# A change to a kernel

A Trainium2 kernel in raw Bass. Each change is traced through the code before it is run; then its result is given, and at the end why.

## The inputs

From the reference program:

~~~python
kernel_name = 'mk_decoder_preln_d4_seqx_r8_71f38a'
~~~

The reference program's inputs, by name, type and shape:

~~~text
x: float32 [32, 64, 128]
ctx_1024: float32 [32, 64, 128]
fside_BxS2_0: float32 [32, 64]
mask_BxS2_ff1: float32 [32, 64]
L0_attn_W: float32 [128, 384]
L0_attn_b: float32 [384]
L0_xattn_ig_kernel: float32 [384, 4]
L0_xattn_ig_bias: float32 [4]
L0_xattn_fg_kernel: float32 [384, 4]
L0_xattn_fg_bias: float32 [4]
L0_xattn_outnorm_weight: float32 [4, 32]
L0_ffn_clip_x: float32 [1]
L0_ffn_clip_down: float32 [1]
L0_ffn_w_gate: float32 [352, 128]
L0_ffn_w_up: float32 [352, 128]
L0_ffn_w_down: float32 [128, 352]
L1_attn_Wq: float32 [128, 128]
L1_attn_bq: float32 [128]
L1_attn_Wk: float32 [128, 128]
L1_attn_bk: float32 [128]
L1_attn_Wv: float32 [128, 128]
L1_attn_bv: float32 [128]
L1_attn_Wo: float32 [128, 128]
L1_attn_bo: float32 [128]
L1_attn_gamma: float32 [16]
L1_xattn_Wq: float32 [128, 128]
L1_xattn_Wk: float32 [128, 32]
L1_xattn_Wv: float32 [128, 32]
L1_xattn_Wo: float32 [128, 128]
L1_xattn_time_bias_weight: float32 []
L1_ffn_ln1_w: float32 [128]
L1_ffn_ln1_b: float32 [128]
L1_ffn_ln2_w: float32 [128]
L1_ffn_ln2_b: float32 [128]
L1_ffn_conv_w: float32 [128, 1, 3]
L1_ffn_attn_w: float32 [128, 384]
L1_ffn_proj_w: float32 [128, 128]
L1_ffn_router_w: float32 [128, 4]
L1_ffn_expert_wv: float32 [4, 128, 1024]
L1_ffn_expert_proj: float32 [4, 512, 128]
L2_attn_W_qkv: float32 [128, 384]
L2_xattn_W: float32 [128, 256]
L2_xattn_b: float32 [128]
L2_ffn_centroids: float32 [8, 128]
L2_ffn_W1: float32 [8, 128, 512]
L2_ffn_b1: float32 [8, 512]
L2_ffn_W2: float32 [8, 512, 128]
L2_ffn_b2: float32 [8, 128]
L3_attn_W_in: float32 [3072, 128]
L3_attn_b_in: float32 [3072]
L3_attn_W_out: float32 [128, 1024]
L3_attn_b_out: float32 [128]
L3_xattn_W_v: float32 [128, 128]
L3_xattn_b_v: float32 [128]
L3_xattn_W_k: float32 [128, 128]
L3_xattn_b_k: float32 [128]
L3_xattn_W_q: float32 [128, 128]
L3_xattn_b_q: float32 [128]
L3_xattn_W_o: float32 [128, 128]
L3_xattn_b_o: float32 [128]
L3_ffn_gate_w: float32 [64, 128]
L3_ffn_gate_b: float32 [64]
L3_ffn_expert_w: float32 [64, 128, 128]
L3_ffn_expert_b: float32 [64, 128]
~~~

## The kernel

This version passes the check below. Parts that the changes do not touch are left out, as marked.

~~~python
from contextlib import ExitStack
from itertools import zip_longest
import numpy as np
import concourse.bass as bass
from concourse import mybir
from concourse.alu_op_type import AluOpType as ALU
ACT = mybir.ActivationFunctionType
F32 = mybir.dt.float32
BF16 = mybir.dt.bfloat16
I32 = mybir.dt.int32
AX = mybir.AxisListType.X
RMAX = bass.bass_isa.ReduceOp.max
NSEQ, SEQ, D = 32, 64, 128
A_GROUPS = 2
HALVES = 2
P = 128
TILES = NSEQ * SEQ // P
TPG = 4
E1, DFF1 = 4, 512
E2, DFF2 = 8, 512
E3 = 64
GROUPS = TILES // TPG
BPG = 2 * TPG
TOK = TPG * P
T2, B2, N2 = TPG // HALVES, BPG // HALVES, TOK // HALVES
# ... lines 26 to 32 left out
QUADS = -(-(NSEQ * SEQ // BLOCK + E3 - 1) // QUAD)
# ... lines 34 to 45 left out
       ("w3q", 1024), ("w3qs", 1024), ("w3k", 1024), ("w3ks", 1024), ("w3v", 1024), ("w3o", 1024),
       ("x3q", 128), ("x3k", 128), ("x3v", 128), ("x3o", 128), ("gate3", 64)]
VECS = [("b0q", 1), ("b0k", 1), ("b1q", 1), ("b1k", 1), ("ln1w", 1), ("ln1b", 1), ("ln2w", 1), ("ln2b", 1),
        ("conv", 3), ("b1g", 32), ("b3q", 8), ("b3qs", 8), ("b3k", 8), ("b3ks", 8), ("b3xq", 1), ("b3xk", 1),
        ("b0v", 128), ("gate0b", 8), ("onw", 128), ("b1v", 64), ("b1o", 128), ("gamma", 16), ("x2bias", 128),
        ("b3v", 512), ("b3o", 128), ("b3xv", 64), ("b3xo", 128), ("gate3b", 64),
        ("clip_x", 1), ("clip_down", 1), ("tbw", 1)]
STEP0 = {"l1x": 0, "l1f": 4, "l3a": 8, "l3x": 12}
D_STEPS, D_SHIFTS = 16, 12
GROUPED = ["l1a", "l1x", "l1f", "l3x"]
# ... lines 56 to 62 stand in the diff
        out[name] = (at, n)
        at += n
    return out, at
class Signal:
    def __init__(self, sem, per):
        self.sem, self.per, self.made = sem, per, 0
    def at(self, g, k):
        return g * self.per + (k + 1)
class Own:
    def __init__(self, eng, sig, g):
        self.eng, self.sig, self.g, self.last = eng, sig, g, None
    def did(self, ins, sig=None):
        sig = sig or self.sig
        ins.then_inc(sig.sem, 1)
        self.last = (sig, sig.made)
        sig.made += 1
        return ins
    def sync(self):
        sig, k = self.last
        self.eng.wait_ge(sig.sem, sig.at(self.g, k))
class Work:
    def __init__(self, T, xg, xn, xnT, ctxT, qT, kT, soft, probsT, v_tm, t_a, bigD, oraw, vbd0, stats, mv, rstd, veps, mlw,
                 small, peak):
        self.T = T
        self.xg, self.xn, self.xnT, self.ctxT, self.qT, self.kT = xg, xn, xnT, ctxT, qT, kT
        self.soft, self.probsT, self.v_tm, self.t_a = soft, probsT, v_tm, t_a
        self.bigD, self.oraw, self.vbd0, self.mlw = bigD, oraw, vbd0, mlw
        self.stats, self.mv, self.rstd, self.veps, self.small, self.peak = stats, mv, rstd, veps, small, peak
# ... lines 91 to 96 stand in the diff
        self.next, self.claims = 0, [None] * BANKS
        self.fill_no, self.read_no, self.slot, self.reader = {}, {}, {}, {}
        self.counts = {"act": 0, "dve": 0}
    def claim(self, pe, g, key, reader):
        while self.claims[self.next] is not None and self.claims[self.next] not in self.read_no:
            self.next = (self.next + 1) % BANKS
        before = self.claims[self.next]
        if before is not None:
            self.wait_read(pe, g, before)
        self.claims[self.next] = key
        self.slot[key] = self.next
        self.next = (self.next + 1) % BANKS
        self.reader[key] = reader
        return self.psum[:, self.slot[key], :]
# ... lines 111 to 117 left out
    def wait_read(self, eng, g, key):
        reader, k = self.read_no[key]
        eng.wait_ge(self.read[reader].sem, self.read[reader].at(g, k))
    def take(self, eng, g, key):
        eng.wait_ge(self.filled.sem, self.filled.at(g, self.fill_no[key]))
        return self.psum[:, self.slot[key], :]
    def done(self, own, key, ins):
        reader, k = self.read_no[key]
        sig = self.read[reader]
        assert sig.made == k, (key, sig.made, k)
        own.did(ins, sig)
def build(nc, io, out, stop=99):
# ... lines 130 to 133 left out
    with ExitStack() as ctx:
# ... lines 135 to 137 left out
        def sig(name, per):
            name = "_".join(str(n) for n in name) if isinstance(name, tuple) else name
            if name not in sems:
                sems[name] = Signal(ctx.enter_context(nc.semaphore(name)), per)
            assert sems[name].per == per, name
            return sems[name]
# ... lines 144 to 175 left out
        w2a_e = region_b[:, 0:4096].rearrange("p (e f) -> p e f", e=E2)
        w2b_e = region_b[:, 4096:8192].rearrange("p (e c o) -> p e c o", e=E2, c=4)
        qk3 = region_b[:, 0:4096].rearrange("p (k c t) -> p k c t", k=2, c=4)
        vbd3 = region_b[:, 4096:8192].rearrange("p (b c e d) -> p b c e d", b=BPG, c=4, e=2)
# ... lines 180 to 185 left out
        t_a = sb("t_a", [P, 3, TOK])
        t_b = sb("t_b", [P, 3, TOK])
        soft = sb("soft", [P, 4, TOK])
# ... lines 189 to 196 left out
        hpad = sb("hpad", [P, BPG, SEQ + 2])
        tbias = sb("tbias", [P, TILES, SEQ])
# ... lines 199 to 204 left out
        b2sb = sb("b2sb", [E2, D])
# ... lines 206 to 213 left out
        mx = sb("mx", [P, 4, 8])
# ... lines 215 to 224 left out
        bigD = t_b[:, 0:2, :].rearrange("p a t -> p (a t)").rearrange("p (j n) -> p j n", j=TPG)
        ranks = t_b[:, 0:2, :].rearrange("p a (t e) -> p (a t) e", e=E3)
        chosen = soft[:, 0:2, :].rearrange("p a (t e) -> p (a t) e", e=E3)
# ... lines 228 to 240 left out
        W0 = Work(TPG, xg=xg[:, :, :], xn=xn[:, :, :], xnT=xnT[:, :], ctxT=ctxT[:, :], qT=qT[:, :], kT=kT[:, :],
                  soft=soft[:, :, :], probsT=probsT[:, :, :], v_tm=v_tm, t_a=t_a[:, :, :], bigD=bigD, oraw=oraw,
                  vbd0=vbd0, stats=stats[:, :, :], mv=mv[:, :, :], rstd=rstd[:, :], veps=veps[:, :], mlw=mlw, small=small, peak=gm[:, 1:2])
        at = {"a": 2048, "b": BPG * 132, "c": 2048 + TPG * 132}
# ... lines 245 to 252 left out
        W1 = Work(TPG, xg=y_g, xn=in_tiles(room("a", 512)), soft=in_rows(room("a", 2048)), probsT=in_rows(room("a", 2048)),
                  t_a=in_rows(room("a", 1536)), xnT=room("b", TOK), ctxT=room("b", TOK), qT=room("b", TOK), kT=room("b", TOK),
# ... lines 255 to 260 left out
        def half(i):
            T, B, N = slice(T2 * i, T2 * i + T2), slice(B2 * i, B2 * i + B2), slice(N2 * i, N2 * i + N2)
            def tiles(ap):
                return ap.rearrange("p (j e) -> p j e", j=T2)
            W = Work(T2, xg=xg[:, T, :], xn=xn[:, T, :], xnT=xnT[:, N], ctxT=ctxT[:, N], qT=qT[:, N], kT=kT[:, N],
                     soft=soft[:, T, :], probsT=probsT[:, T, :], v_tm=tiles(mT[:, 0, N]), t_a=t_a[:, :, N], bigD=None, oraw=None,
                     vbd0=None, stats=stats[:, T, :], mv=mv[:, T, :], rstd=rstd[:, T], veps=veps[:, T], mlw=None,
                     small=small_of[i], peak=None)
            W.y_g, W.oT, W.t_b, W.mT, W.vbd, W.hpad = y_g[:, T, :], oT[:, N], t_b[:, :, N], mT[:, :, N], vbd[:, B], hpad[:, B, :]
            W.mx, W.rs, W.g4 = mx[:, T, :], rs[:, i, :], g4[:, T, :]
            W.g4b, W.g4c, W.onehot = tiles(qT[:, N2 * i:N2 * i + 128]), tiles(qT[:, N2 * i + 128:N2 * i + 256]), tiles(oT[:, N2 * i:N2 * i + 128])
            W.grouped4 = [t_b[:, 0, N], t_b[:, 1, N], t_b[:, 2, N], qT[:, N]]
            W.gT, W.o_tm = kT[0:E2, N], tiles(t_a[:, 2, N])
            W.acts, W.o3, W.oT3, W.qk3, W.vbd3 = acts[:, :, :, N], o3[:, T, :], oT3[:, :, N], qk3[:, :, :, N], vbd3[:, B]
            return W
        HALF = [half(i) for i in range(HALVES)]
# ... lines 277 to 281 left out
        def bc(ap, shape):
            return ap.to_broadcast(shape)
        S_, A_, B_, C_, D_ = (banks("setup", 9, 0, 9), banks("a", 27 * A_GROUPS, 17 * A_GROUPS, 10 * A_GROUPS), banks("b", 9, 5, 4),
                              banks("c", 1, 0, 1), banks("d", *D_BANKS))
# ... lines 286 to 290 left out
        def settle(eng):
            eng.nop(nofuse=True)
        def step3(W, odd):
            return W.soft[:, :, :].rearrange("p t (q e k) -> p t q e k", q=4, e=2)[:, :, :, odd, :]
# ... lines 295 to 297 left out
        def _(pe):
# ... lines 299 to 306 left out
            def seq(ap, b):
                return ap[:, SEQ * b:SEQ * b + SEQ]
# ... lines 309 to 331 left out
            for i in range(2):
                pe.wait_ge(sig("setup_diag", 2).sem, i + 1)
                full(S_, 0, ("ct_rows", i), C["blockones"], t_a[:, i, :], "dve")
                full(S_, 0, ("mask_rows", i), C["blockones"], t_b[:, i, :], "dve")
            for i, w in enumerate((wg_nat, wu_nat)):
# ... lines 337 to 348 left out
            S_.fill("wds_rows", mm(b[:, 0:P], C["ones"], t_a[:, 2, 0:P]))
            def single_head(B, g, t, wqkv, n_ln, xn_sig, probs, W):
# ... lines 351 to 363 left out
                turn(B, g, (t, "pT"), lambda j: W.soft[:, 0, P * j:P * j + P], T=W.T)
# ... lines 365 to 371 left out
            def program_a(g, s, W):
# ... lines 373 to 375 left out
                yield from single_head(A_, g, t, C["w0_qkv"], 0, XN, sig(("a_probs", s), 1), W)
# ... lines 377 to 405 left out
                def cT(j):
# ... lines 407 to 409 left out
                    for p in range(2):
                        ins = tr(b[:, P * p:P * p + P], W.soft[:, j, P * p:P * p + P])
# ... lines 412 to 424 left out
            with nc.tensor.Fori(0, GROUPS // A_GROUPS) as g:
                take_turns(*(program_a(g, s, WORK[s]) for s in range(A_GROUPS)))
            with nc.tensor.Fori(0, GROUPS) as g:
                def src(j):
                    if j == 0:
                        pe.wait_ge(sig("b_xq", 1).sem, sig("b_xq", 1).at(g, 0))
                    return t_a[:, 1, P * j:P * j + P]
# ... lines 432 to 437 left out
            with nc.tensor.Fori(0, GROUPS) as g:
                b = C_.claim(pe, g, "down", "dve")
# ... lines 440 to 444 left out
                C_.fill("down", ins)
# ... lines 446 to 451 left out
            def mix(g, t, W, i, pT):
# ... lines 453 to 455 left out
                b = psum[:, D_.slot[key], :]
# ... lines 457 to 475 left out
            def softmax_heads(g, t, s, W):
                def scores(i):
                    b = D_.claim(pe, g, (t, "s", i), "dve")
                    wait_grouped(g, (t, "q"), s, i)
                    for tt in range(2):
                        for e in range(2):
                            q = 2 * tt + e
                            ins = mm(b[64 * e:64 * e + 64, 256 * tt:256 * tt + 256], seq(W.grouped4[i], q),
                                     W.mT[:, :, SEQ * q:SEQ * q + SEQ])
                    D_.fill((t, "s", i), ins)
                def probs_turn(i):
                    b = D_.claim(pe, g, (t, "pT", i), "act")
                    EX = sig(("d_exp", s), D_STEPS)
                    pe.wait_ge(EX.sem, EX.at(g, STEP0[t[0]] + i))
                    for p in range(4):
                        ins = tr(b[:, P * p:P * p + P], W.soft[:, i % 2, P * p:P * p + P])
                    D_.fill((t, "pT", i), ins)
                for n in range(6):
                    if n < 4:
                        scores(n)
                    if 1 <= n < 5:
                        probs_turn(n - 1)
                    if n >= 2:
                        i = n - 2
                        D_.wait_read(pe, g, (t, "pT", i))
                        if i == 0:
                            D_.wait_read(pe, g, (t, "v"))
                        mix(g, t, W, i, lambda tt, p, e: W.probsT[:, i % 2, 256 * tt + P * p + 64 * e:256 * tt + P * p + 64 * e + 64])
                    yield
            def program_d(g, s, W):
# ... lines 506 to 571 left out
                def down(e, w):
# ... lines 573 to 630 left out
                D_.wait_read(pe, g, (("l3a", s), "xnT"))
                for hh in range(2):
# ... lines 633 to 649 left out
                    pe.wait_ge(QK.sem, QK.at(g, 8 * hh + 7))
# ... lines 651 to 663 left out
                    for j in range(T2):
                        b = D_.claim(pe, g, (t, "pT", j), "act")
                        EX = sig(("d_exp", s), D_STEPS)
                        pe.wait_ge(EX.sem, EX.at(g, STEP0["l3a"] + 2 * hh + 1))
# ... lines 668 to 741 left out
            with nc.tensor.Fori(0, PASSES) as g:
# ... lines 743 to 748 left out
                def blocks(q):
                    _, columns_of = nc.values_load_multi_w_load_instructions(
# ... lines 751 to 773 left out
        def _(act):
# ... lines 775 to 876 left out
            def softmax_heads(own, g, t, s, W):
                SH, EX = sig(("d_shift", s), D_SHIFTS), sig(("d_exp", s), D_STEPS)
                for n in range(6):
                    if n < 4:
                        p = W.soft[:, n % 2, :]
                        if t[0] == "l3x":
                            D_.wait_read(act, g, (t, "s", n))
                            run(own, p, p, ACT.Exp, EX, scale=SC8)
                        else:
                            act.wait_ge(SH.sem, SH.at(g, STEP0[t[0]] + n))
                            run(own, p, p, ACT.Exp, EX)
                    if 1 <= n < 5:
                        evac(D_, own, g, (t, "pT", n - 1), W.probsT[:, (n - 1) % 2, :])
                    yield
            def program_d(own, g, s, W):
# ... lines 892 to 948 left out
                for e in range(E2):
                    if e >= 2:
                        D_.take(act, g, (t, "down", e - 2))
# ... lines 952 to 954 left out
                    if e == 4:
                        evac(D_, own, g, (t, "gT"), W.gT, N2, rows=slice(0, E2))
                    yield
                yield
                evac(D_, own, g, (("l3a", s), "xnT"), W.xnT, N2)
                yield
                for hh in range(2):
                    t = ("l3a", s, hh)
# ... lines 963 to 965 left out
                    SH, EX = sig(("d_shift", s), D_SHIFTS), sig(("d_exp", s), D_STEPS)
                    for odd in range(2):
                        act.wait_ge(SH.sem, SH.at(g, STEP0["l3a"] + 2 * hh + odd))
                        run(own, step3(W, odd), step3(W, odd), ACT.Exp, EX)
# ... lines 970 to 985 left out
                yield from softmax_heads(own, g, t, s, W)
                evac(D_, own, g, (t, "oT"), W.oT, N2)
            wait_load(act, "sorted_blank")
            with nc.scalar.Fori(0, GROUPS) as g:
                own = Own(act, sig("d_act", D_OWN["act"]), g)
                take_turns(*(program_d(own, g, s, HALF[s]) for s in range(HALVES)))
# ... lines 992 to 1007 left out
        def _(dve):
            V = nc.vector
            def norm_stats(own, g, src, ph, W):
# ... lines 1011 to 1013 left out
                settle(dve)
                for j in range(W.T):
                    own.did(V.bn_aggr(W.mv[:, j, :], W.stats[:, j, :]), sig(ph + "_var", N_NORMS[ph[0]]) if j == W.T - 1 else None)
            def norm_scale(own, g, src, dst, ph, n_rstd, xn_sig, W):
                R = sig(ph + "_rstd", N_NORMS[ph[0]])
                dve.wait_ge(R.sem, R.at(g, n_rstd))
                for j in range(W.T):
                    own.did(V.tensor_scalar(dst[:, j, :], src[:, j, :], W.mv[:, j, 0:1], W.rstd[:, j:j + 1],
                                            ALU.subtract, ALU.mult), xn_sig)
            def first_max(own, W, values, n, hot, made=None):
                shape = [P, W.T, n]
                m = W.small[:, 0, 0:W.T]
                own.did(V.tensor_reduce(m, values, AX, ALU.max))
                own.sync()
                tmp = W.t_a[:, 1, 0:W.T * n].rearrange("p (j e) -> p j e", e=n)
                own.did(V.tensor_tensor(tmp, values, bc(m.unsqueeze(2), shape), ALU.is_equal))
                own.sync()
                own.did(V.tensor_tensor(tmp, tmp, bc(C["desc"][:, 0:n].unsqueeze(1), shape), ALU.mult))
                own.sync()
                m2 = W.small[:, 1, 0:W.T]
                own.did(V.tensor_reduce(m2, tmp, AX, ALU.max))
                own.sync()
                own.did(V.tensor_tensor(hot, tmp, bc(m2.unsqueeze(2), shape), ALU.is_equal), made)
            def heads(ap, h):
                return ap.rearrange("p (h d) -> p h d", h=h)
            def single_head(B, own, g, t, bv, dst, shift, exp, W, probs=None):
                b = B.take(dve, g, (t, "v"))[:, 0:P * W.T]
                v4 = heads(b, W.T)
                if bv is None:
                    B.done(own, (t, "v"), V.tensor_copy(W.v_tm[:, :, :], v4))
                else:
                    B.done(own, (t, "v"), V.tensor_tensor(W.v_tm[:, :, :], v4, bc(bv.unsqueeze(1), [P, W.T, D]), ALU.add))
                b = B.take(dve, g, (t, "s"))[:, 0:P * W.T]
                s4 = heads(W.soft[:, 0, 0:P * W.T], W.T)
                B.done(own, (t, "s"), V.scalar_tensor_tensor(s4, heads(b, W.T), D ** -0.5,
                                                            bc(C["bd_causal"].unsqueeze(1), [P, W.T, P]), ALU.mult, ALU.add))
                own.sync()
                m = W.small[:, 0, 0:W.T]
                own.did(V.tensor_reduce(m, s4, AX, ALU.max))
                own.sync()
                own.did(V.tensor_tensor(s4, s4, bc(m.unsqueeze(2), [P, W.T, P]), ALU.subtract), shift)
                yield
                dve.wait_ge(exp.sem, exp.at(g, 0))
                if probs is not None:
                    own.did(V.tensor_tensor(W.soft[:, 0, :], W.soft[:, 0, :], W.soft[:, 2, :], ALU.subtract))
                    own.sync()
                    own.did(V.scalar_tensor_tensor(W.soft[:, 0, :], W.soft[:, 0, :], 1.0, W.soft[:, 1, :], ALU.add, ALU.mult), probs)
                    own.sync()
                own.did(V.tensor_reduce(W.small[:, 1, 0:W.T], s4, AX, ALU.add))
# ... lines 1063 to 1072 left out
                B.done(own, (t, "o"), ins)
# ... lines 1074 to 1082 left out
            S_.done(own, "ct", V.tensor_copy(small[:, 1, 0:TILES], b[:, 0:TILES]))
            own.sync()
            DG = sig("setup_diag", 2)
            for i in range(2):
                for k, dst in ((1, t_a), (0, t_b)):
                    ins = V.tensor_tensor(heads(dst[:, i, :], 8), bc(C["eye64"].unsqueeze(1), [P, 8, SEQ]),
                                          bc(small[:, k, 8 * i:8 * i + 8].unsqueeze(2), [P, 8, SEQ]), ALU.mult)
                    own.did(ins, DG if k == 0 else None)
            for i in range(2):
                tb = tbias[:, 8 * i:8 * i + 8, :]
                b = S_.take(dve, 0, ("ct_rows", i))
                S_.done(own, ("ct_rows", i), V.tensor_tensor(tb, heads(b, 8), bc(small[:, 1, 8 * i:8 * i + 8].unsqueeze(2), [P, 8, SEQ]), ALU.subtract))
# ... lines 1095 to 1101 left out
                S_.done(own, ("mask_rows", i), V.scalar_tensor_tensor(tb, tb, C["tbw"], heads(b, 8), ALU.mult, ALU.add))
# ... lines 1103 to 1108 left out
            for i, w in enumerate((wg_nat, wu_nat)):
                sc = wsc[0:FF0C, 4 * i:4 * i + 4]
                own.did(V.tensor_reduce(sc, w, AX, ALU.max, apply_absolute_value=True))
# ... lines 1112 to 1116 left out
                own.did(V.tensor_tensor(w, w, bc(small[0:FF0C, 2, 0:4].unsqueeze(2), [FF0C, NCH0, D]), ALU.mult))
# ... lines 1118 to 1120 left out
                own.did(V.tensor_scalar(w, w, MAGIC, None, ALU.subtract), WQ)
            sc = wsc[:, 16:17]
            own.did(V.tensor_reduce(sc, wdn_nat, AX, ALU.max, apply_absolute_value=True))
# ... lines 1124 to 1130 left out
            own.did(V.tensor_scalar(wdn_nat, wdn_nat, MAGIC, None, ALU.subtract), WQ)
            own.did(V.tensor_scalar(t_a[:, 2, 0:P], C["ident"], sc, None, ALU.mult), WQ)
            for i, w in enumerate((wgT, wuT)):
                b = S_.take(dve, 0, ("wT", i))
                S_.done(own, ("wT", i), V.tensor_copy(w[:, :], b[:, 0:FF0]))
            b = S_.take(dve, 0, ("wT", 2))
            S_.done(own, ("wT", 2), V.tensor_copy(wdT[:, :, :], heads(b[0:FF0C, :], NCH0)))
            b = S_.take(dve, 0, "wds_rows")
            S_.done(own, "wds_rows", V.tensor_copy(wdsB[:, :], b[:, 0:P]))
# ... lines 1140 to 1146 left out
            def program_a(own, g, s, W):
# ... lines 1148 to 1155 left out
                yield from single_head(A_, own, g, ("l0a", s), C["b0v"], W.xg, sig(("a_shift", s), 1), sig(("a_exp", s), 1), W,
# ... lines 1157 to 1160 left out
                A_.done(own, (t, "ctx_gates"), V.tensor_tensor(ctx_gates, b[:, 0:32].rearrange("p (j k) -> p j k", j=TPG),
                                                               bc(C["gate0b"].unsqueeze(1), [P, TPG, 8]), ALU.add))
# ... lines 1163 to 1167 left out
                A_.done(own, (t, "gates"), V.tensor_tensor(gates, b[:, 0:32].rearrange("p (j k) -> p j k", j=TPG), ctx_gates, ALU.add))
# ... lines 1169 to 1174 left out
                own.did(V.scalar_tensor_tensor(ml(3), gates[:, :, 4:8], 0.0, ml(2), ALU.min, ALU.subtract), sig(("a_logf", s), 1))
                b = A_.take(dve, g, (t, "cum"))
                A_.done(own, (t, "cum"), V.tensor_copy(W.mlw[:, 4, :], b[:, 0:16]))
                own.sync()
                own.did(V.tensor_tensor(ml(5), gates[:, :, 0:4], ml(4), ALU.subtract))
                own.sync()
                own.did(V.tensor_tensor(W.bigD[:, :, :].rearrange("p j (h t) -> p (j h) t", h=4),
                                        bc(C["eye64"].unsqueeze(1), [P, 16, SEQ]),
                                        bc(W.mlw[:, 5, :].unsqueeze(2), [P, 16, SEQ]), ALU.mult), sig(("a_wdiag", s), 1))
                yield
                def log_decay(j):
                    b = A_.take(dve, g, (t, "w", j))
                    sd = heads(W.soft[:, j, 0:256], 4)
                    A_.done(own, (t, "w", j), V.tensor_tensor(sd, heads(b[:, 0:256], 4), bc(C["causal"].unsqueeze(1), [P, 4, SEQ]), ALU.add))
                    own.sync()
                    own.did(V.tensor_reduce(W.mlw[:, 6, 4 * j:4 * j + 4], sd, AX, ALU.max))
                    own.sync()
                    own.did(V.tensor_tensor(sd, sd, bc(W.mlw[:, 6, 4 * j:4 * j + 4].unsqueeze(2), [P, 4, SEQ]), ALU.subtract),
                            sig(("a_dshift", s), 4))
                def weigh(j):
                    dve.wait_ge(sig(("a_dlog", s), 4).sem, sig(("a_dlog", s), 4).at(g, j))
                    own.did(V.tensor_tensor(W.soft[:, j, 256:512], W.soft[:, j, 256:512], W.probsT[:, j, 256:512], ALU.mult))
                    own.did(V.tensor_tensor(W.soft[:, j, 0:256], W.soft[:, j, 0:256], W.bigD[:, j, :], ALU.subtract))
                    own.sync()
                    own.did(V.scalar_tensor_tensor(W.soft[:, j, 0:256], W.soft[:, j, 0:256], 1.0, W.soft[:, j, 256:512],
# ... lines 1200 to 1207 left out
                h = heads(W.t_a[:, 0, :], 16)
                sq = heads(W.t_a[:, 1, :], 16)
                o16 = W.oraw[:, :, :, 0:32].rearrange("p j h d -> p (j h) d")
                def per_head(i):
                    return bc(W.mlw[:, i, :].unsqueeze(2), [P, 16, 32])
                own.did(V.scalar_tensor_tensor(ml(7), W.oraw[:, :, :, 32], -1.0, W.oraw[:, :, :, 32], ALU.mult, ALU.max))
                own.did(V.tensor_reduce(W.mlw[:, 6, :], o16, AX, ALU.add))
# ... lines 1215 to 1220 left out
                own.did(V.tensor_tensor(h, o16, per_head(6), ALU.subtract))
# ... lines 1222 to 1226 left out
                own.did(V.tensor_reduce(W.mlw[:, 8, :], sq, AX, ALU.add))
# ... lines 1228 to 1233 left out
                own.did(V.tensor_tensor(heads(W.t_a[:, 0, :], 4), heads(W.t_a[:, 0, :], 4), bc(C["onw"].unsqueeze(1), [P, TPG, D]), ALU.mult))
# ... lines 1235 to 1240 left out
                own.did(V.tensor_tensor(W.xg[:, :, :], W.xg[:, :, :], heads(W.t_a[:, 0, :], 4), ALU.add))
                own.sync()
                settle(dve)
# ... lines 1244 to 1248 left out
                own.did(V.tensor_reduce(W.peak, W.xn[:, :, :].rearrange("p j d -> p (j d)"), AX, ALU.max, apply_absolute_value=True))
# ... lines 1250 to 1252 left out
            with V.Fori(0, GROUPS // A_GROUPS) as g:
                own = Own(dve, sig("a_dve", D_OWN["a"]), g)
                take_turns(*(program_a(own, g, s, WORK[s]) for s in range(A_GROUPS)))
# ... lines 1256 to 1266 left out
            with V.Fori(0, GROUPS) as g:
                own = Own(dve, sig("b_dve", 2), g)
                own.did(V.tensor_scalar(t_a[:, 0, :], xn_all[:, bass.ds(g * TOK, TOK)], gm[:, 1:2], 127.0, ALU.mult, ALU.min))
                own.sync()
                own.did(V.tensor_scalar(t_a[:, 1, :], t_a[:, 0, :], -128.0, MAGIC, ALU.max, ALU.add), sig("b_xq", 1))
                for c in range(NCH0):
                    b = B_.take(dve, g, ("up", c))
                    B_.wait_read(dve, g, ("gate", c))
                    B_.done(own, ("up", c), V.scalar_tensor_tensor(
                        h_all[:, c, bass.ds(g * TOK, TOK)], b[0:FF0C, :], wsc[0:FF0C, 12 + c:13 + c], soft[0:FF0C, c, :],
                        ALU.mult, ALU.mult))
                own.sync()
                settle(dve)
# ... lines 1280 to 1289 left out
            with V.Fori(0, GROUPS) as g:
# ... lines 1291 to 1295 left out
                b = C_.take(dve, g, "down")
                y = heads(t_a[:, 0, :], TPG)
                C_.done(own, "down", V.scalar_tensor_tensor(y, heads(b, TPG), gm[:, 2:3], bc(wdsB[:, :].unsqueeze(1), [P, TPG, D]),
# ... lines 1299 to 1303 left out
            def values(own, g, t, W, bias):
                b = D_.take(dve, g, (t, "v"))
                for e in range(2):
# ... lines 1307 to 1311 left out
                    else:
                        ins = V.tensor_tensor(o, i, bc(bias[r, :].rearrange("p (q d) -> p q d", q=8).unsqueeze(1), [64, B2, 8, 8]), ALU.add)
                    if e == 0:
                        own.did(ins)
                D_.done(own, (t, "v"), ins)
            def head_out(own, g, t, W):
                b = D_.take(dve, g, (t, "o"))
                o = b[:, 0:288].rearrange("p (h d) -> p h d", h=32)
                dst = heads(W.o_tm.rearrange("p t d -> p (t d)"), 32)
                if t[0] == "l1a":
                    dve.wait_ge(sig("decay_ready", 1).sem, 1)
                    own.did(V.tensor_copy(W.rs.rearrange("p (t h) -> p t h", t=2), bc(decay[:, :].unsqueeze(1), [P, 2, 16])))
                else:
                    own.did(V.reciprocal(W.rs, o[:, :, 8]))
                own.sync()
                D_.done(own, (t, "o"), V.tensor_tensor(dst, o[:, :, 0:8], bc(W.rs.unsqueeze(2), [P, 32, 8]), ALU.mult))
            def add_out(own, g, key, dst):
                b = D_.take(dve, g, key)
                D_.done(own, key, V.tensor_tensor(dst, dst, heads(b[:, 0:N2], T2), ALU.add))
                own.sync()
            def add_bias(own, dst, bias):
                own.sync()
                own.did(V.tensor_tensor(dst, dst, bc(bias.unsqueeze(1), [P, T2, D]), ALU.add))
                own.sync()
# ... lines 1336 to 1360 stand in the diff
                for j in range(T2):
                    ins = V.scalar_tensor_tensor(dst[:, j, :], b[:, P * j:P * j + P], gate[:, j, e:e + 1], dst[:, j, :],
                                                 ALU.mult, ALU.add)
                    if j < T2 - 1:
                        own.did(ins)
                D_.done(own, (t, "down", e), ins)
            def program_d(own, g, s, W):
                XN = sig(("d_xn", s), T2 * 9)
                ph = "d%d" % s
                tiles = bass.ds(g * TPG + s * T2, T2)
                own.did(V.tensor_copy(W.xg, x_all[:, tiles, :]))
                own.sync()
                norm_stats(own, g, W.xg, ph, W)
                yield
                t = ("l1a", s)
                norm_scale(own, g, W.xg, W.xn, ph, 0, XN, W)
                yield
                values(own, g, t, W, C["b1v"])
                add_bias(own, W.xg, C["b1o"])
                yield
                for n in range(5):
                    if n < 4:
# ... lines 1383 to 1390 stand in the diff
                yield
                t = ("l1x", s)
                norm_scale(own, g, W.xg, W.xn, ph, 1, XN, W)
                yield
                values(own, g, t, W, None)
                yield
                mask = bc(tbias[:, tiles, :].unsqueeze(2), [P, 2, 4, SEQ])
                yield from softmax_heads(own, g, t, s, W, mask)
                yield
                add_out(own, g, (t, "out"), W.xg)
# ... lines 1401 to 1406 left out
                t = ("l1f", s)
# ... lines 1408 to 1412 left out
                own.did(V.tensor_scalar(xs, W.hpad[:, :, 0:SEQ], conv[:, 0:1], None, ALU.mult))
                own.sync()
                own.did(V.scalar_tensor_tensor(xs, W.hpad[:, :, 1:SEQ + 1], conv[:, 1:2], xs, ALU.mult, ALU.add))
                own.sync()
                own.did(V.scalar_tensor_tensor(xs, W.hpad[:, :, 2:SEQ + 2], conv[:, 2:3], xs, ALU.mult, ALU.add), sig(("d_conv", s), 1))
                b = D_.take(dve, g, (t, "qk"))
                src = b.rearrange("p (j h d) -> p j h d", j=2, h=32)
                dst = W.t_b[:, 0:2, :].rearrange("p j (h d) -> p j h d", h=32)
                tmp = W.t_a[:, 0:2, :].rearrange("p j (h d) -> p j h d", h=32)
                for j in range(T2):
                    def table(name, a, z):
                        return bc(C[name][:, a:z].unsqueeze(1), [P, 32, z - a])
# ... lines 1425 to 1429 left out
                D_.done(own, (t, "qk"), ins)
                own.sync()
                own.did(V.tensor_tensor(W.t_b[:, 0:2, :], W.t_b[:, 0:2, :], W.t_a[:, 0:2, :], ALU.add), sig(("d_rope8", s), 1))
# ... lines 1433 to 1435 left out
                yield from softmax_heads(own, g, t, s, W, causal2)
# ... lines 1437 to 1445 left out
                D_.done(own, (t, "router"), V.tensor_copy(lg, heads(b[:, 0:T2 * E1], T2)))
# ... lines 1447 to 1449 left out
                for e in range(E1 + 1):
                    if e < E1:
                        for c in range(4):
# ... lines 1453 to 1455 left out
                            D_.done(own, (t, "val", e, c), V.tensor_tensor(W.acts[:, e % 2, c, :], W.t_b[:, n % 3, :], b[:, 0:N2], ALU.mult))
# ... lines 1457 to 1467 left out
                own.did(V.tensor_reduce(W.small[:, 5, 0:B2], heads(W.ctxT, B2), AX, ALU.add))
                own.sync()
                own.did(V.tensor_scalar(heads(W.t_a[:, 0, :], B2), bc(W.small[:, 5, 0:B2].unsqueeze(2), [P, B2, SEQ]), 1.0 / SEQ,
                                        None, ALU.mult), sig(("d_ctxmean", s), 1))
                yield
                yield from single_head(D_, own, g, ("l2a", s), None, W.xg, sig(("d_shift2", s), 1), sig(("d_exp2", s), 1), W)
# ... lines 1474 to 1481 left out
                t = ("l2m", s)
# ... lines 1483 to 1485 left out
                D_.done(own, (t, "cent"), V.tensor_scalar(W.g4[:, :, 0:E2], heads(b[:, 0:T2 * E2], T2), -1.0, 88.0, ALU.mult, ALU.min))
# ... lines 1487 to 1490 left out
                gt, g2 = W.g4[:, :, 0:E2], W.g4b[:, :, 0:E2]
# ... lines 1492 to 1495 left out
                one1 = W.onehot[:, :, 0:E2]
                first_max(own, W, gt, E2, one1)
# ... lines 1498 to 1500 left out
                one2 = W.g4c[:, :, 0:E2]
                first_max(own, W, g2, E2, one2)
# ... lines 1503 to 1507 left out
                own.did(V.tensor_reduce(W.small[:, 2, 0:T2], one2, AX, ALU.add))
# ... lines 1509 to 1511 left out
                own.did(V.tensor_tensor(one2, one2, bc(W.small[:, 3, 0:T2].unsqueeze(2), [P, T2, E2]), ALU.mult), sig(("d_gates2", s), 1))
                own.sync()
                for e in range(E2 + 1):
# ... lines 1515 to 1519 left out
                    if e < E2:
# ... lines 1521 to 1527 left out
                QK = sig(("d_rope64", s), 16)
                for hh in range(2):
                    t = ("l3a", s, hh)
                    for k, names in enumerate((("b3q", "b3qs"), ("b3k", "b3ks"))):
                        for c in range(4):
                            n = 8 * hh + 4 * k + c
                            if n >= 3:
                                dve.wait_ge(QK.sem, QK.at(g, n - 3))
                            for i, (buf, table) in enumerate(((W.t_a, "sinF" if k else "sinFq"), (W.t_b, "cosF" if k else "cosFq"))):
                                b = D_.take(dve, g, (t, "p", k, c, i))
                                D_.done(own, (t, "p", k, c, i), V.scalar_tensor_tensor(
                                    heads(buf[:, n % 3, :], B2), heads(b[:, 0:N2], B2), C[names[i]][:, 4 * hh + c:4 * hh + c + 1],
                                    bc(C[table].unsqueeze(1), [P, B2, SEQ]), ALU.add, ALU.mult))
                        yield
                    if hh == 0:
                        dve.wait_ge(sig("d_vbd3_zero", 1).sem, sig("d_vbd3_zero", 1).at(g, 0))
                    for i in range(T2):
                        b = D_.take(dve, g, (t, "v", i))
                        for e in range(2):
                            r = slice(64 * e, 64 * e + 64)
                            bias = C["b3v"][r, 256 * hh:256 * hh + 256].rearrange("p (q d) -> p q d", q=4)
                            ins = V.tensor_tensor(W.vbd3[r, 2 * i:2 * i + 2, :, e, :],
                                                  b[r, :].rearrange("p (s q d) -> p s q d", s=2, q=4),
                                                  bc(bias.unsqueeze(1), [64, 2, 4, 64]), ALU.add)
                            if e == 0:
                                own.did(ins)
                        D_.done(own, (t, "v", i), ins)
                    yield
                    for odd in range(2):
                        soft_step(own, g, (t, "s", odd), s, odd, step3(W, odd), causal2, W)
                    yield
                    EX = sig(("d_exp", s), D_STEPS)
                    dve.wait_ge(EX.sem, EX.at(g, STEP0["l3a"] + 2 * hh + 1))
                    for j in range(T2):
                        own.did(V.tensor_reduce(W.rs[:, 8 * j:8 * j + 8], heads(W.soft[:, j, :], 8), AX, ALU.add))
# ... lines 1563 to 1566 left out
                    for j in range(T2):
                        b = D_.take(dve, g, (t, "o", j))
                        D_.done(own, (t, "o", j), V.tensor_tensor(heads(W.o3[:, j, :], 8), heads(b, 8),
                                                                  bc(W.rs[:, 16 + 8 * j:24 + 8 * j].unsqueeze(2), [P, 8, 64]), ALU.mult))
# ... lines 1571 to 1581 left out
                yield from softmax_heads(own, g, t, s, W, None)
                yield
                add_out(own, g, (t, "out"), W.xg)
                settle(dve)
                own.did(V.tensor_copy(x_all[:, tiles, :], W.xg))
                own.sync()
            with V.Fori(0, GROUPS) as g:
                own = Own(dve, sig("d_dve", D_OWN["dve"]), g)
                take_turns(*(program_d(own, g, s, HALF[s]) for s in range(HALVES)))
# ... lines 1591 to 1598 left out
            for q in range(GROUPS):
                dve.wait_ge(sig("e_rstd", GROUPS).sem, q + 1)
                for j in range(TPG * q, TPG * q + TPG):
                    own.did(V.tensor_scalar(xn_keep[:, j, :], x_all[:, j, :], e_mv[:, j, 0:1], e_rstd[:, j:j + 1],
                                            ALU.subtract, ALU.mult), sig("e_xn", TILES))
            for q in range(GROUPS):
                b = R_.take(dve, 0, ("gate", q))
                R_.done(own, ("gate", q), V.tensor_tensor(g4[:, :, :], heads(b[:, 0:TPG * E3], TPG),
                                                          bc(C["gate3b"].unsqueeze(1), [P, TPG, E3]), ALU.add))
# ... lines 1608 to 1610 left out
            sums = [t_a[:, 0, 2 * E3 * i:2 * E3 * (i + 1)] for i in range(2)]
            own.did(V.memset(t_a[:, 0, 0:4 * E3], 0.0))
            own.did(V.memset(tiles_before[:, 0, :], 0.0))
            own.sync()
            for i in range(2):
# ... lines 1616 to 1622 left out
                R_.done(own, ("count", i), ins)
                own.sync()
                b = R_.take(dve, 0, ("rank", i))
                R_.done(own, ("rank", i), V.tensor_tensor(ranks[:, 8 * i:8 * i + 8, :], tiles_before[:, 8 * i:8 * i + 8, :],
# ... lines 1627 to 1632 left out
            own.did(V.tensor_scalar(nb, nb, MAGIC, None, ALU.subtract))
# ... lines 1634 to 1643 left out
            own.did(V.tensor_tensor(small[:, 2, :], ends, nb, ALU.subtract))
            own.did(V.memset(small[:, 0, 0:32], 0.0))
            own.sync()
            own.did(V.tensor_reduce(small[:, 0, 0:1], small[:, 3, :], AX, ALU.add))
# ... lines 1648 to 1650 left out
            own.did(V.tensor_tensor(ranks[:, :, :], ranks[:, :, :], bc(small[:, 2, :].unsqueeze(1), shape), ALU.add))
# ... lines 1652 to 1654 left out
            own.did(V.tensor_reduce(small[:, 4, 0:TILES], ranks[:, :, :], AX, ALU.add))
# ... lines 1656 to 1658 left out
            R_.done(own, "block", V.tensor_copy(block_w, b[0:1, 0:P]))
            for q in range(GROUPS):
                b = R_.take(dve, 0, ("bias", q))
                xs = x_all[:, TPG * q:TPG * q + TPG, :]
                R_.done(own, ("bias", q), V.tensor_tensor(xs, xs, heads(b, TPG), ALU.add))
            with V.Fori(0, PASSES) as g:
                own = Own(dve, sig("e_loop_dve", 0), g)
                for q in range(QPP):
                    b = E_.take(dve, g, ("y", q, 1))
                    E_.done(own, ("y", q, 1), V.tensor_copy(y_blocks[:, q, 512:1024], b[0:BLOCK, :]))
# ... lines 1669 to 1674 left out
        def _(pool):
            G = nc.gpsimd
            def root(own, g, ph, n, W):
                VS = sig(ph + "_var", N_NORMS[ph[0]])
                pool.wait_ge(VS.sem, VS.at(g, n))
                own.did(G.tensor_tensor(W.veps[:, :], W.mv[:, :, 1], eps_c[:, 0:W.T], ALU.add))
                own.sync()
                own.did(G.tensor_tensor(W.rstd[:, :], W.veps[:, :], neghalf[:, 0:W.T], ALU.pow), sig(ph + "_rstd", N_NORMS[ph[0]]))
            own = Own(pool, sig("setup_pool", 12), 0)
            own.did(G.memset(neghalf[:, :], -0.5))
            own.did(G.memset(eps_c[:, :], 1e-5))
            own.did(G.memset(C_tiny, 2.0 ** -60))
            own.did(G.memset(C_negmagic, -MAGIC), sig("pool_constants", 1))
            own.did(G.memset(vbd[:, :, :, :, :], 0.0))
            for W in WORK:
                own.did(G.memset(W.vbd0[:, :, :, :, :], 0.0))
            own.did(G.memset(hpad[:, :, :], 0.0))
            own.sync()
            for e in range(2):
                own.did(G.memset(vbd[64 * e:64 * e + 64, :, :, e, 8:9], 1.0))
            for e in range(2):
                for s, W in enumerate(WORK):
                    own.did(G.memset(W.vbd0[64 * e:64 * e + 64, :, :, e, 32:33], 1.0),
# ... lines 1698 to 1701 left out
            own.did(G.tensor_tensor(decay[:, :], C["gamma"], bc(C["pos"], [P, 16]), ALU.pow), sig("decay_ready", 1))
            with G.Fori(0, GROUPS // A_GROUPS) as g:
                own = Own(pool, sig("a_pool", 3 * A_GROUPS), g)
                for n in range(4):
                    for s, W in enumerate(WORK):
                        if n == 2:
                            VS = sig("a%d_var" % s, N_NORMS["a"])
                            pool.wait_ge(VS.sem, VS.at(g, 2))
                            own.did(G.tensor_tensor(W.mlw[:, 0, :], W.mlw[:, 8, :], neghalf[:, :], ALU.pow),
                                    sig("a%d_rstd" % s, N_NORMS["a"]))
                        else:
                            root(own, g, "a%d" % s, n, W)
            pool.wait_ge(sig("a_max", A_GROUPS).sem, GROUPS)
# ... lines 1715 to 1747 stand in the diff
                pool.wait_ge(sig("e_var", GROUPS).sem, q + 1)
                own.did(G.tensor_tensor(e_veps[:, r], e_mv[:, r, 1], eps_c[:, :], ALU.add))
                own.sync()
                own.did(G.tensor_tensor(e_rstd[:, r], e_veps[:, r], neghalf[:, 0:TPG], ALU.pow), sig("e_rstd", GROUPS))
            pool.wait_ge(sig("e_slots", 1).sem, 1)
            wait_load(pool, "sorted_blank")
            row_of = [bass.IndirectOffsetOnAxis(ap=slot_of[:, t:t + 1], axis=0) for t in range(TILES)]
            for t in range(TILES):
                G.indirect_dma_start(sorted_dram, row_of[t], xn_keep[:, t, :], None).then_inc(sig("scattered", 16 * TILES).sem, 16)
            pool.wait_ge(loaded("y_out", QPP).sem, 16 * QPP * PASSES)
            for t in range(TILES):
                G.indirect_dma_start(y_back[:, t, :], None, y_dram, row_of[t]).then_inc(sig(("gathered", t // TPG), 16 * TPG).sem, 16)
        @block.sync
        def _(sp):
# ... lines 1762 to 1780 left out
            for i, W in enumerate(WORK):
# ... lines 1782 to 1784 left out
            for i, W in enumerate(WORK):
                load_vbd0(("vbd0", i), i, W)
            zeros = hpad[:, :, :].rearrange("p s t -> p (s t)")[:, 0:D]
            dma(sorted_dram.rearrange("(t p) d -> p t d", p=P), bc(zeros.unsqueeze(1), [P, SLOTS // P, D]), "sorted_blank")
# ... lines 1789 to 1791 left out
            with sp.Fori(0, GROUPS // A_GROUPS) as g:
                for i, W in enumerate(WORK):
                    A_.take(sp, g, (("l0x", i), "qk", 3))
                    load_ctxT(("ctxT_a", i), (g + 1) * A_GROUPS + i, W)
                for i, W in enumerate(WORK):
# ... lines 1797 to 1803 left out
            C_.take(sp, GROUPS - 1, "down")
            load_exp2()
            with sp.Fori(0, GROUPS - 1) as g:
                D_.take(sp, g, (("l3a", HALVES - 1, 1), "o", T2 - 1))
                load_exp2()
                D_.take(sp, g, (("l3x", HALVES - 1), "v"))
                load_ctxT("ctxT_d", g + 1)
            D_.take(sp, GROUPS - 1, (("l3a", HALVES - 1, 1), "o", T2 - 1))
# ... lines 1812 to 1815 left out
            def pass_out(g, more):
                def reload(q):
                    if more:
                        E_.take(sp, g, ("T", q))
                        settle(sp)
                        load_sorted(g + 1, q)
                reload(0)
                for q in range(QPP):
                    if q + 1 < QPP:
                        reload(q + 1)
                    for i in range(2):
                        E_.wait_read(sp, g, ("y", q, i))
                        settle(sp)
# ... lines 1829 to 1847 left out
def tables():
    r = np.arange(P)
    pos = r % SEQ
    seq = r // SEQ
    same = seq[:, None] == seq[None, :]
    k = np.arange(SEQ)
    t = {"ident": np.eye(P), "bd_causal": np.where(same & (pos[None, :] <= pos[:, None]), 0.0, NEG),
# ... lines 1855 to 1859 left out
         "before": r[:, None] < r[None, :], "row": r[:, None], "pos": pos[:, None], "desc": np.broadcast_to(64.0 - k, (P, SEQ))}
# ... lines 1861 to 1869 left out
    return np.concatenate([np.asarray(t[n], np.float32) for n, _ in CONSTS], axis=1)
def columns(parts, given):
    for n, w in parts:
        assert given[n].shape == (P, w), (n, given[n].shape)
    return np.ascontiguousarray(np.concatenate([given[n] for n, _ in parts], axis=1))
def kernel(**inputs):
    import concourse.bacc as bacc
    from concourse.bass_utils import run_bass_kernel_spmd
# ... lines 1878 to 1925 left out
    flat = ctx.reshape(NSEQ * SEQ, D)
    ctxT = np.concatenate([flat.T, flat[0:A_GROUPS * TOK].T], axis=1)
    cv = np.concatenate([ctx, ctx[0:A_GROUPS * BPG]], axis=0).reshape(NSEQ + A_GROUPS * BPG, SEQ, 2, 2, 32)
# ... lines 1929 to 1932 left out
    def chunks(w):
        e, _, o = w.shape
        return w.reshape(e, 4, P, o).transpose(2, 0, 1, 3).reshape(P, -1)
    sent = {
        "x": a["x"].reshape(NSEQ * SEQ, D), "consts": tables(), "wa": columns(W_A, wa), "wd": columns(W_D, wd),
# ... lines 1938 to 1947 left out
    out = nc.dram_tensor("out_dram", (NSEQ, SEQ, D), F32, kind="ExternalOutput").ap()
# ... lines 1949 to 1953 left out
~~~

## The check

Each version is built for the chip and then run in the instruction-level simulator with its race detector on. The run must end, and the outputs must be finite and agree with the reference within bounds. A version can fail by a data race, a semaphore race, a deadlock, NaN or inf, wrong values, a read of memory that it has not written, or a refusal by the build. The simulator fills memory that was never written with NaN and refuses most reads of bytes that still belong to an earlier tile.

## Change 1, to the kernel above

~~~diff
--- before.py
+++ after.py
@@ -56,7 +56,7 @@
 SC64 = 64.0 ** -0.5
 N_NORMS = {"a": 4, "d": 10}
 D_BANKS = (406, 186, 220)
-D_OWN = {"a": 122, "act": 24, "dve": 238, "pool": 21}
+D_OWN = {"a": 122, "act": 24, "dve": 214, "pool": 21}
 def offsets(parts):
     at, out = 0, {}
     for name, n in parts:
@@ -91,6 +91,9 @@
 def take_turns(*programs):
     for _ in zip_longest(*programs):
         pass
+def pause(steps):
+    for _ in range(steps):
+        yield
 class Banks:
     def __init__(self, filled, act_read, dve_read, psum):
         self.filled, self.read, self.psum = filled, {"act": act_read, "dve": dve_read}, psum
@@ -1336,25 +1339,23 @@
             def soft_step(own, g, key, s, slot, p, mask, W):
                 b = D_.take(dve, g, key).rearrange("p (t h k) -> p t h k", t=2, h=4)
                 m = W.mx[:, slot, :].rearrange("p (t h) -> p t h", t=2)
-                m_all = bc(m.unsqueeze(3), [P, 2, 4, SEQ])
                 if mask is None:
                     own.did(V.tensor_reduce(m, b, AX, ALU.max))
                     own.sync()
-                    D_.done(own, key, V.tensor_tensor(p, b, m_all, ALU.subtract))
+                    D_.done(own, key, V.tensor_tensor(p, b, bc(m.unsqueeze(3), [P, 2, 4, SEQ]), ALU.subtract))
                     return
                 D_.done(own, key, V.tensor_tensor(p, b, mask, ALU.add))
                 own.sync()
-                own.did(V.tensor_reduce(m, p, AX, ALU.max))
-                own.sync()
-                own.did(V.tensor_tensor(p, p, m_all, ALU.subtract), sig(("d_shift", s), D_SHIFTS))
+                own.did(V.tensor_reduce(m, p, AX, ALU.max), sig(("d_max", s), D_SHIFTS))
             causal2 = bc(C["causal"].unsqueeze(1).unsqueeze(1), [P, 2, 4, SEQ])
             def softmax_heads(own, g, t, s, W, mask):
                 for n in range(6):
                     if n < 4:
                         soft_step(own, g, (t, "s", n), s, n % 2, W.soft[:, n % 2, :].rearrange("p (t h k) -> p t h k", t=2, h=4),
                                   mask, W)
-                    yield
-                head_out(own, g, t, W)
+                    if n == 5:
+                        head_out(own, g, t, W)
+                    yield
             def combine(own, g, t, e, dst, gate):
                 b = D_.take(dve, g, (t, "down", e))
                 own.sync()
@@ -1383,8 +1384,9 @@
                         b = D_.take(dve, g, (t, "s", n))
                         D_.done(own, (t, "s", n), V.tensor_tensor(heads(W.probsT[:, n % 2, :], 8), heads(b, 8),
                                                                   bc(C["tri01"].unsqueeze(1), [P, 8, SEQ]), ALU.mult))
-                    yield
-                head_out(own, g, t, W)
+                    else:
+                        head_out(own, g, t, W)
+                    yield
                 yield
                 add_out(own, g, (t, "out"), W.xg)
                 norm_stats(own, g, W.xg, ph, W)
@@ -1715,33 +1717,61 @@
             G.partition_all_reduce(gm[:, 3:4], gm[:, 0:1], P, RMAX).then_inc(sig("max_x", 1).sem, 1)
             pool.wait_ge(sig("b_max", 1).sem, GROUPS)
             G.partition_all_reduce(gm[:, 3:4], gm[:, 0:1], P, RMAX).then_inc(sig("max_h", 1).sem, 1)
+            def program_d(own, g, s, W):
+                def norm(n):
+                    root(own, g, "d%d" % s, n, W)
+                def less_max(k, slot, p):
+                    MX = sig(("d_max", s), D_SHIFTS)
+                    pool.wait_ge(MX.sem, MX.at(g, k))
+                    m = W.mx[:, slot, :].rearrange("p (t h) -> p t h", t=2)
+                    own.did(G.tensor_tensor(p, p, bc(m.unsqueeze(3), [P, 2, 4, SEQ]), ALU.subtract), sig(("d_shift", s), D_SHIFTS))
+                def softmax_heads(name):
+                    for n in range(4):
+                        less_max(STEP0[name] + n, n % 2, W.soft[:, n % 2, :].rearrange("p (t h k) -> p t h k", t=2, h=4))
+                        yield
+                norm(0)
+                yield from pause(9)
+                norm(1)
+                yield from pause(3)
+                yield from softmax_heads("l1x")
+                yield from pause(3)
+                norm(2)
+                yield
+                norm(3)
+                yield from pause(4)
+                yield from softmax_heads("l1f")
+                yield from pause(3)
+                for n, steps in ((4, 6), (5, 4), (6, 2), (7, 10)):
+                    norm(n)
+                    yield from pause(steps)
+                norm(8)
+                if s == HALVES - 1:
+                    D_.take(pool, g, (("l2m", s), "down", E2 - 1))
+                    settle(pool)
+                    for e in range(2):
+                        own.did(G.memset(vbd3[64 * e:64 * e + 64, :, :, 1 - e, :], 0.0), sig("d_vbd3_zero", 1) if e else None)
+                        own.sync()
+                        settle(pool)
+                yield from pause(2)
+                for hh in range(2):
+                    t = ("l3a", s, hh)
+                    for k in range(2):
+                        if hh and not k:
+                            D_.take(pool, g, (("l3a", s, 0), "s", 1))
+                        for c in range(4):
+                            n = 8 * hh + 4 * k + c
+                            D_.wait_read(pool, g, (t, "p", k, c, 1))
+                            own.did(G.tensor_tensor(W.qk3[:, k, c, :], W.t_a[:, n % 3, :], W.t_b[:, n % 3, :], ALU.add),
+                                    sig(("d_rope64", s), 16))
+                        yield
+                    yield
+                    for odd in range(2):
+                        less_max(STEP0["l3a"] + 2 * hh + odd, odd, step3(W, odd))
+                    yield from pause(4)
+                norm(9)
             with G.Fori(0, GROUPS) as g:
                 own = Own(pool, sig("d_pool", D_OWN["pool"]), g)
-                def roots(n):
-                    for s, W in enumerate(HALF):
-                        root(own, g, "d%d" % s, n, W)
-                for n in range(8):
-                    roots(n)
-                for s in range(HALVES):
-                    D_.take(pool, g, (("l2m", s), "down", E2 - 1))
-                settle(pool)
-                for e in range(2):
-                    own.did(G.memset(vbd3[64 * e:64 * e + 64, :, :, 1 - e, :], 0.0), sig("d_vbd3_zero", 1) if e else None)
-                    own.sync()
-                    settle(pool)
-                roots(8)
-                for hh in range(2):
-                    for k in range(2):
-                        for s, W in enumerate(HALF):
-                            t = ("l3a", s, hh)
-                            if hh and not k:
-                                D_.take(pool, g, (("l3a", s, 0), "s", 1))
-                            for c in range(4):
-                                n = 8 * hh + 4 * k + c
-                                D_.wait_read(pool, g, (t, "p", k, c, 1))
-                                own.did(G.tensor_tensor(W.qk3[:, k, c, :], W.t_a[:, n % 3, :], W.t_b[:, n % 3, :], ALU.add),
-                                        sig(("d_rope64", s), 16))
-                roots(9)
+                take_turns(*(program_d(own, g, s, HALF[s]) for s in range(HALVES)))
             own = Own(pool, sig("e_pool", GROUPS), 0)
             for q in range(GROUPS):
                 r = slice(TPG * q, TPG * q + TPG)
~~~

### Trace

1. The diff, hunk by hunk.
   - `D_OWN["dve"]` goes from 238 to 214, the per-trip count of semaphore `d_dve`.
   - `pause(steps)` is a new generator of bare yields.
   - Masked `soft_step` loses a sync and its subtract; its max now signals new semaphore `("d_max", s)`, 12 per trip.
   - `head_out` moves from after the last yield to before it, in DVE `softmax_heads` and in the l1a loop.
   - Pool's group-D body becomes `program_d` per half under `take_turns`. It gains `less_max`, which reads `W.mx` and `W.soft` and increments `d_shift`. The vbd3 clearing now takes only the `HALVES - 1` "down" and follows `norm(8)`.

2. Constant 214. The old masked step counted its max on `d_dve`; the add counts on the bank read semaphore and the subtract counted on `d_shift`. Masked steps per half are 4 in l1x, 4 in l1f and 2 x 2 in l3a, or 12; two halves give 24, and 238 - 24 = 214. For pool, `root` puts one `did` on its own signal: 10 x 2 = 20. The e=0 memset adds one; the e=1 memset goes to `d_vbd3_zero`. That is 21, the unchanged constant. `less_max` goes to `d_shift` and the rope adds to `d_rope64` (2 x 2 x 4 = 16).

3. Indices of `d_max` and `d_shift`. `MX.at(g, k)` is 12g + k + 1. DVE makes them in the order l1x 0..3, l1f 4..7, l3a 8..11. Pool uses `STEP0[name] + n` (0.., 4..) and 8 + 2*hh + odd. At g=0, l1x n=0 waits for 1; l1f n=2 waits for 7; l3a hh=1 odd=1 waits for 12; at g=1 the first wait is for 13. ACT waits for the same numbers on `d_shift`, which only pool now increments, in that order. In l3x the mask is None: neither signal is used and ACT waits on the bank read. Each semaphore has one incrementing engine, so no wait can be met by another engine's increment.

4. Does pool read finished data? DVE adds into p, `own.sync()` waits for that add, and the reduce increments `d_max` on completion. Pool's wait therefore covers both p and `W.mx[:, slot, :]`. The subtract increments `d_shift` on completion, and ACT's `act.wait_ge(SH.sem, ...)` precedes Exp. Every operand is SBUF (`soft`, `mx`), so the rule in the Trainium skill's PSUM page that GpSimd cannot reach PSUM is not touched. Shapes are [P,2,4,64] on all three operands, for `step3` too: p, t, q, k with e fixed. The subtract is elementwise, so no Q7 core reads another core's partitions.

5. Can DVE overwrite soft or mx while pool still reads it? Step n+2 reuses slot n%2. Take n=2: DVE waits for PE's fill of ("s",2). PE issues `scores(2)` after `probs_turn(0)`, which waited for `EX` step 0; that follows ACT's Exp, which follows pool's subtract of step 0. The chain closes for soft[0] and mx[0]. Step 1 uses the other slot. Between l1x and l1f, and into l3a, the same chain runs, because the later score fills follow the earlier transposes on PE. In l3a, DVE waits for `EX` at 2*hh+1 before summing, so pool's reads of both mx slots are over before hh=1 and before l3x writes mx. While pool subtracts odd=0, DVE may write odd=1: `step3` picks e=0 against e=1, disjoint columns, and `mx` slots 0 and 1.

6. Does moving `head_out` break `assert sig.made == k`? In softmax chunk 5 neither half had DVE work before, and the old `head_out` fell in chunk 6. Now chunk 5 holds it and chunk 6 is empty. Both halves are in step: the old stream was (empty s0, empty s1, head s0, head s1) and the new one is (head s0, head s1, empty, empty). For l1a, n=4 had no work for the same reason. The DVE instruction order is the same, so the read order and the sync targets are the same.

7. Do the new pool pauses put pool's queue in a deadlocking order? Pool runs in order. `take_turns` alternates s0 and s1, and a yield stands between successive items of one half, so each item is s0 then s1 whatever the pause lengths. Norms keep the old order 0(s0), 0(s1), 1(s0), and so on. Softmax: DVE chunk n does `soft_step(n)` for s0 then s1, and pool does `less_max(n)` likewise. DVE reaches step 2 only after pool step 0, which is earlier in the queue. At l1x n=3 the item waits on 4 and precedes norm 2, whose variance follows l1x's output. Some norm_stats lines around norms 2 to 4 are left out; the printed l1x and l1f DVE code places norm 1 before l1x, and `combine`'s layer follows l1f. No contradiction is visible.

8. The l3a tail. DVE's rope chunk for s0 does four c values and waits for `QK.at(g, n - 3)`; pool's four adds for s0 stand together before s1's four. At n=3 DVE needs pool's n=0, whose bank reads are already issued. After k=0 and k=1 come an empty pool step, then both `less_max`. For s0 at hh=1, pool waits for reads DVE issues after the hh=0 softmax work of both halves; that work needs `less_max` of s1 at hh=0, which stands earlier in pool's queue. No cycle closes.

9. The dropped take of half 0's "down". `filled` is one signal, and PE fills s0's last "down" before s1's in the same turn, so s1's later count covers s0's. The Trainium skill's TensorE page states that matmuls complete in program order. vbd3 is the w2b range and qk3 is the w2a range of region_b; all readers have then finished. Half 0's rope writes to qk3 come after `pause(2)`, hence after half 1's take in pool's queue. `norm(8)` now precedes the memset, but its statistics do not need vbd3, and DVE waits for `d_vbd3_zero` only before writing the values. The hh=1 take of ("s",1) is kept for each half.

10. Names. `pause` is defined at module level; `root`, `bc`, `step3`, `HALF` and `settle` are in scope. Two semaphores are added (d_max for s=0 and 1); the total cannot be formed from the printed lines. No buffer is added.

11. Weighing. The riskiest new access is pool's in-place subtract on `W.soft` beside DVE's next writes. It closes through `d_max` before it, and `d_shift`, Exp, the PE transpose and the next score fill after it. The second risk is pool's queue order, which the alternating turns keep consistent with DVE's. The remaining doubt lies in left-out norm lines. The forecast is that the version passes.

Verdict before the run: it passes the check (chance of passing: 87 in 100).

### Result

The version passed the check.

## Why change 1 passed

A near version deadlocked:

~~~text
DeadlockException: Deadlock detected!
simulate(): machine quiescent with 11 timeline(s) still parked — deadlock:
  Core 0: DVE waits for an instruction of its own.
  The program has branches, so an instruction said to be still to come may never run.
  Core 0: DVE is stuck at I-6162 (BNStats, kernel.py:1015): d_dve (Sem228) is 215 and must be >= 239. DVE I-6148 (TensorCopy, kernel.py:1372) adds 1 on each pass of its loop, and DVE is stuck in that loop at I-6162; 213 more instructions would add to it.
[cut]
~~~

From that version to this one:

~~~diff
--- before.py
+++ after.py
@@ -57,5 +57,5 @@
 N_NORMS = {"a": 4, "d": 10}
 D_BANKS = (406, 186, 220)
-D_OWN = {"a": 122, "act": 24, "dve": 238, "pool": 21}
+D_OWN = {"a": 122, "act": 24, "dve": 214, "pool": 21}
 def offsets(parts):
     at, out = 0, {}
~~~

The easiest place to break is the hand-kept count `"dve": 214`. The rule comes from the code: `at` returns `g * self.per + (k + 1)`, while the semaphore itself rises only by the increments really made in each trip. The first trip multiplies `per` by zero and cannot expose an error; the second can.

The change takes one `own.did` on `d_dve` out of each masked `soft_step`: the max now signals `("d_max", s)`. The add counts on the bank's read semaphore, and the old subtract counted on `d_shift`. Per half there are 4 masked steps in l1x, 4 in l1f and 4 in l3a, so 12; two halves make 24, and 238 - 24 = 214.

The near version keeps 238. Its message fits exactly: one trip leaves 214, the next trip's `V.tensor_copy(W.xg, x_all[:, tiles, :])` makes 215, and `own.sync()` wants 238 + 0 + 1 = 239. The 213 remaining increments of the trip lie beyond DVE's stuck instruction, so DVE waits for itself.

The handover to pool also holds: `own.sync()` after the add and the `d_max` increment come before pool's subtract, and pool's `d_shift` comes before ACT's Exp.

On a chip. No chip run of this version is shown, and a pass in the simulator leaves that open.

The trace in hindsight. The forecast was right. Step 2 decided it, deriving 214 from 24 removed increments and confirming 21 for pool. Step 7 is false where it says "a yield stands between successive items of one half": the two `less_max` calls of l3a have none between them, nor has `norm(8)` before the clearing of vbd3; the norms still alternate s0, s1. Step 9's "PE fills s0's last "down" before s1's" rested on left-out PE lines, and step 6's unchanged order after l1f on left-out DVE lines. The pass settles, for the simulator, step 7's doubt about left-out norm lines and step 10's unformed semaphore total.

To carry over. When a change moves an instruction's increment to another semaphore inside a loop whose waits are computed as trip times a hand-kept constant, recount that constant and test the first wait of the second trip.
